# Time-mixing layer with a shared expert and routed experts over token sequences

A Trainium2 kernel in raw Bass, and a series of changes to it. Each change is traced through the code, then its result is given.

The kernel runs a time-mixing block and a shared expert over SEQS sequences in `first_pass`, then routed experts in `expert_tiles`, and joins the parts in `combine`. Each stage is a software pipeline: every engine runs its own `body(i, par)` through `steps`, with the first and last iterations unrolled and the middle ones in a `Fori` of pairs. A body calls work for several sequences at once, such as `i + 1`, `i - 2` and `i - 3`, and `inside` drops the calls whose sequence does not exist. Many buffers come in pairs chosen by the parity of the sequence or of q, and most float32 operands of the matmuls are split into a rounded high part and a low remainder. Within a stage, counting semaphores order the engines: an engine waits until a count shows that its input is written, or that the earlier readers of its output buffer are done.

## The inputs

The reference program's inputs, by name, type and shape:

~~~text
L0_attn_x: float32 [16, 512, 256]
L0_attn_Wk: float32 [256, 256]
L0_attn_Wv: float32 [256, 256]
L0_attn_Wr: float32 [256, 256]
L0_attn_Wo: float32 [256, 256]
L0_attn_spatial_decay: float32 [256]
L0_attn_spatial_first: float32 [256]
L0_attn_mix_k: float32 [256]
L0_attn_mix_v: float32 [256]
L0_attn_mix_r: float32 [256]
L0_ffn_gate_w: float32 [8, 256]
L0_ffn_gate_b: float32 [8]
L0_ffn_w1: float32 [8, 256, 256]
L0_ffn_b1: float32 [8, 256]
L0_ffn_w3: float32 [8, 256, 256]
L0_ffn_b3: float32 [8, 256]
L0_ffn_w2: float32 [8, 256, 256]
L0_ffn_b2: float32 [8, 256]
L0_ffn_ws1: float32 [512, 256]
L0_ffn_bs1: float32 [512]
L0_ffn_ws3: float32 [512, 256]
L0_ffn_bs3: float32 [512]
L0_ffn_ws2: float32 [256, 512]
L0_ffn_bs2: float32 [256]
~~~

## The kernel

This version passes the check below. Parts that the changes do not touch are left out, as marked.

~~~python
from contextlib import ExitStack
import concourse.bass as bass
from concourse import mybir
F32 = mybir.dt.float32
F32R = mybir.dt.float32r
ALU = mybir.AluOpType
ACT = mybir.ActivationFunctionType
P = 128
EPS = 1e-5
NOBODY = 1e9
def inside(s, n):
    return not isinstance(s, int) or 0 <= s < n
def wait(eng, sem, count):
    if not isinstance(count, int) or count > 0:
        eng.wait_ge(sem, count)
def hold(pool, scratch, held, step, *waits):
    for sem, count in waits:
        wait(pool, sem, count)
    wait(pool, held, step)
    pool.tensor_tensor(scratch[:, 0:1], scratch[:, 1:2], scratch[:, 1:2], ALU.add).then_inc(held, 1)
SCALES = 4
HALF, PER_ROW, EPSILON, MINUS_HALF = range(4)
# ... lines 23 to 26 left out
def layernorm_scales(pool, consts, stats, sums, half_diff, var, mean, rstd, ordered, s, ready, negative=False):
    pool.tensor_tensor(sums[:, :, :], stats[:, :, 1:3], stats[:, :, 4:6], ALU.add)
    pool.tensor_tensor(half_diff[:, :], stats[:, :, 1], stats[:, :, 4], ALU.subtract).then_inc(ordered, 1)
    pool.wait_ge(ordered, s * SCALES + 1)
    pool.tensor_tensor(mean[:, :], sums[:, :, 0], consts[:, MINUS_HALF if negative else HALF, :], ALU.mult)
# ... lines 32 to 40 left out
def landed(s, parity, dmas=1):
    return (s - parity + 2) * (8 * dmas)
def steps(eng, body, first, loop_first, loop_end, end):
    for i in range(first, loop_first):
        body(i, i % 2)
    with eng.Fori(loop_first // 2, loop_end // 2) as pair:
        body(pair * 2, 0)
        body(pair * 2 + 1, 1)
    for i in range(loop_end, end):
        body(i, i % 2)
def split_weights(nc, attn_w, mix, ffn_w, gate_w, w_hi, w_lo, wo_hi, wo_lo, w13, w2, gw):
    K, V, R = range(3)
    HERE, SHIFT, REST = range(3)
    CC, C = attn_w.shape[2:]
    W13 = w13["hi"].shape[1] * w13["hi"].shape[2] * w13["hi"].shape[3]
    with ExitStack() as ctx:
        def sb(name, shape, dt=F32):
            return ctx.enter_context(nc.sbuf_tensor(f"w_{name}", shape, dt))
        def sem(name):
            return ctx.enter_context(nc.semaphore(f"w_{name}"))
# ... lines 61 to 80 left out
        def _(sp):
            sp.dma_start(mix_c[:, :, :], mix).then_inc(mix_in, 16)
            sp.dma_start(w_raw[:, :, :, :], attn_w).then_inc(w_in, 16)
            sp.dma_start(ffn_raw[:, :], ffn_w).then_inc(ffn_in, 16)
            sp.dma_start(gw_raw[:, :, :], gate_w).then_inc(ffn_in, 16)
        @block.scalar
        def _(act):
            act.wait_ge(ffn_in, 32)
            act.activation(flat(w13["hi"][:, :, :, :]), ffn_raw[:, 0:W13], ACT.Copy).then_inc(ffn_hi_ready, 1)
            act.activation(flat(w2["hi"][:, :, :]), ffn_raw[:, W13:], ACT.Copy).then_inc(ffn_hi_ready, 1)
            act.activation(gw["hi"][:, :, :], gw_raw[:, :, :], ACT.Copy).then_inc(ffn_hi_ready, 1)
            act.wait_ge(mixed_ready, 1)
            act.activation(w_hi[:, :, :, :], w_mixed[:, :, :, :], ACT.Copy).then_inc(hi_ready, 1)
            act.activation(wo_hi[:, :, :], w_raw[:, 3, :, :], ACT.Copy).then_inc(hi_ready, 1)
        @block.gpsimd
        def _(pool):
            pool.wait_ge(ffn_hi_ready, 3)
            pool.tensor_tensor(flat(w2["lo"][:, :, :]), ffn_raw[:, W13:], words(flat(w2["hi"][:, :, :])), ALU.subtract)
            pool.tensor_tensor(gw["lo"][:, :, :], gw_raw[:, :, :], words(gw["hi"][:, :, :]), ALU.subtract)
# ... lines 100 to 118 left out
def first_pass(nc, x, attn_w, mix, decay, first, ident, tri, ones, ffn_w, shared_biases, gate_w, gate_b, rank_start,
               earlier, region_start, numbers, logits, rank, count, x1_dram, shared_y, slots_x):
    SEQS, T, C = x.shape
    SUBS = T // P
    ROW = slots_x.shape[1]
    CC = C // P
    SHIFTED = C // 4
    Q = shared_biases.shape[2]
    E = gate_w.shape[2]
    assert CC == 2 and SUBS == 4 and 2 * SHIFTED == P and T == 512 and SEQS % 2 == 0 and Q == 4
    K, V, R = range(3)
    HERE, SHIFT, REST = range(3)
    with ExitStack() as ctx:
        def sb(name, shape, dt=F32):
            return ctx.enter_context(nc.sbuf_tensor(f"f_{name}", shape, dt))
        def psum(name, shape):
            return ctx.enter_context(nc.psum_tensor(f"f_{name}", shape, F32))
        def sem(name):
            return ctx.enter_context(nc.semaphore(f"f_{name}"))
# ... lines 138 to 167 left out
        g = [sb(f"g{c}", [P, T]) for c in range(CC)]
        g_hi = sb("g_hi", [P, CC, T], F32R)
        g_lo = sb("g_lo", [P, CC, T], F32R)
        on = sb("on", [P, SUBS, C])
        x1 = [sb(f"x1{p}", [P, SUBS, C]) for p in range(2)]
        xf = [sb(f"xf{p}", [P, SUBS, ROW]) for p in range(2)]
        f_hi = [sb(f"f_hi{p}", [P, CC, T], F32R) for p in range(2)]
        f_lo = [sb(f"f_lo{p}", [P, CC, T], F32R) for p in range(2)]
        act_h = [sb(f"act_h{p}", [P, T]) for p in range(2)]
        h = [sb(f"h{p}", [P, T]) for p in range(2)]
        h_hi = sb("h_hi", [P, Q, T], F32R)
        h_lo = sb("h_lo", [P, Q, T], F32R)
        y = [sb(f"y{half}", [P, SUBS // 2, C]) for half in range(2)]
        tri_in = sb("tri_in", [P, P])
        ones_in = sb("ones_in", [P, P])
        tri_s = sb("tri", [P, P], F32R)
        ones_s = sb("ones", [P, P], F32R)
        gate_bias = sb("gate_bias", [P, E])
        start_s = sb("rank_start", [P, E])
# ... lines 187 to 199 left out
        scratch = sb("scratch", [P, 2])
        LN_X, LN_O, LN_X1 = range(3)
        stats = [[sb(f"stats{k}{p}", [P, SUBS, 6]) for p in range(2)] for k in range(3)]
        sums = [[sb(f"sums{k}{p}", [P, SUBS, 2]) for p in range(2)] for k in range(3)]
# ... lines 204 to 257 left out
        h_ready = sem("h_ready")
        hhi_ready = sem("hhi_ready")
        hlo_ready = sem("hlo_ready")
        y_done = sem("y_done")
        y_read = sem("y_read")
# ... lines 263 to 269 left out
        counts_read = sem("counts_read")
        placing = sem("placing")
        at_ready = sem("at_ready")
        scratch_ready = sem("scratch_ready")
        held = sem("held")
        sent = [sem(f"sent{p}") for p in range(2)]
        CONSTS = 11
        RANK_STEPS, PLACE_STEPS = 6, 3
        block = ctx.enter_context(nc.Block())
        LOOP = (4, SEQS - 2)
        END = SEQS + 3
        def by_tiles(rows):
            return rows.rearrange("(j p) c -> p j c", p=P)
        @block.sync
        def _(sp):
            sp.dma_start(eye[:, :], ident).then_inc(consts_in, 16)
            sp.dma_start(decay_c[:, :], decay).then_inc(consts_in, 16)
            sp.dma_start(first_c[:, :], first).then_inc(consts_in, 16)
            sp.dma_start(bias[:, :, :], shared_biases).then_inc(consts_in, 16)
            sp.dma_start(tri_in[:, :], tri).then_inc(consts_in, 16)
            sp.dma_start(ones_in[:, :], ones).then_inc(consts_in, 16)
            sp.dma_start(gate_bias[:, :], gate_b.to_broadcast([P, E])).then_inc(consts_in, 16)
            sp.dma_start(start_s[:, :], rank_start.to_broadcast([P, E])).then_inc(consts_in, 16)
            sp.dma_start(earlier_s[:, 0, :, :].rearrange("p a b -> p (a b)"), earlier.to_broadcast([P, E * E]))\
                .then_inc(consts_in, 16)
            sp.dma_start(count[:, :], region_start.to_broadcast([P, E])).then_inc(consts_in, 16)
            sp.dma_start(number_s[:, :], numbers).then_inc(consts_in, 16)
            def body(i, par):
                s = i - 3
                if inside(s, SEQS):
                    for half in range(2):
                        sp.wait_ge(y_read, 2 * s + half + 1)
                        at = (s * 2 + half) * (T // 2)
                        sp.dma_start(by_tiles(shared_y[bass.ds(at, T // 2), :]), y[half][:, :, :])\
                            .then_inc(y_stored[half], 16)
                n = i + 2
                if inside(n, SEQS):
                    wait(sp, xn_ready, n - 1)
                    sp.dma_start(x_in[par][:, :, :], by_tiles(x[n, :, :])).then_inc(x_loaded[par], 16)
                if inside(i, SEQS):
                    wait(sp, x1_ready, i - 1)
                    sp.dma_start(x_res[par][:, :, :], by_tiles(x[i, :, :])).then_inc(res_loaded[par], 16)
                s = i - 1
                if inside(s, SEQS):
                    sp.wait_ge(x1_ready, s + 1)
                    sp.dma_start(by_tiles(x1_dram[s, :, :]), x1[1 - par][:, :, :]).then_inc(x1_stored[1 - par], 16)
                s = i + 1
                if inside(s, SEQS):
                    for ready, z, zs in ((zhi_ready, z_hi[:, 0, :].bitcast(F32), zs_hi[:, :].bitcast(F32)),
                                         (zlo_ready, z_lo[:, 0, :].bitcast(F32), zs_lo[:, :].bitcast(F32))):
                        sp.wait_ge(ready, s + 1)
                        sp.dma_start(zs[0:SHIFTED, 1:T], z[0:SHIFTED, 0:T - 1]).then_inc(zs_ready, 16)
                        sp.dma_start(zs[SHIFTED:P, 0:T - 1], z[SHIFTED:P, 1:T]).then_inc(zs_ready, 16)
            steps(sp, body, -2, *LOOP, END)
            for p in range(2):
                sp.wait_ge(x1_stored[p], 16 * (SEQS // 2))
# ... lines 326 to 328 left out
        def _(pe):
# ... lines 330 to 419 left out
            def outer(s, half):
                if not inside(s, SEQS):
                    return
                if half == 0:
                    pe.wait_ge(hlo_ready, (s + 1) * Q)
                    pe.wait_ge(counts_read, min(s + 2, SEQS) if isinstance(s, int) else s + 2)
                else:
# ... lines 427 to 436 left out
            def body(i, par):
                kvr(i, 0)
                turn_xf(i - 2, par, 1)
                project(i - 1)
                route(i - 2, par)
                kvr(i, 1)
                count_tokens(i - 2)
                inner(i - 2, par, 0)
                outer(i - 3, 0)
                inner(i - 2, par, 1)
                outer(i - 3, 1)
                inner(i - 2, par, 2)
                turn(i + 1)
                inner(i - 2, par, 3)
                turn_xf(i - 1, 1 - par, 0)
            steps(pe, body, -1, *LOOP, END)
        @block.scalar
        def _(act):
            act.wait_ge(consts_in, 16 * CONSTS)
            act.activation(ew[:, :], decay_c[:, :], ACT.Exp, scale=1.0 / T).then_inc(ew_ready, 1)
            act.wait_ge(u_ready, 1)
            act.wait_ge(scratch_ready, 2)
            def exps(s, c):
                if not inside(s, SEQS):
                    return
                act.wait_ge(kvr_done, 2 * s + c + 1)
                wait(act, den_ready, 2 * s + c - 1)
                act.activation(ek[c][:, :], k_ps[:, :], ACT.Exp).then_inc(exps_ready, 1)
                act.activation(eku[c][:, :], k_ps[:, :], ACT.Exp, bias=u[:, c:c + 1]).then_inc(exps_ready, 1)
                act.activation(er[c][:, :], r_ps[:, :], ACT.Exp, scale=-1.0).then_inc(exps_ready, 1)
            def prepare(i, which, function):
                wait(act, warmed, 2 * (i + 1) + which)
                act.activation(warm[:, 1:2], warm[:, 0:1], function).then_inc(warmed, 1)
            def high(s):
# ... lines 471 to 474 left out
                if not isinstance(s, int) or s > 0:
                    act.wait_ge(zs_ready, 64 * s)
                act.activation(z_hi[:, :, :], turn_ps[:, :, :], ACT.Copy).then_inc(zhi_ready, 1)
            def g_high(s, c):
                if not inside(s, SEQS):
                    return
                act.wait_ge(g_ready, 2 * s + c + 1)
                wait(act, o_done, s)
                act.activation(g_hi[:, c, :], g[c][:, :], ACT.Copy).then_inc(ghi_ready, 1)
            def normalise_x1(s, p):
                if not inside(s, SEQS):
                    return
                act.wait_ge(offset_ready, s + 1)
                wait(act, sent[p], landed(s - 2, p, 2 * SUBS))
                wait(act, f_turned, 2 * s - 2)
                for j in range(SUBS):
                    last = act.activation(xf[p][:, j, 0:C], x1[p][:, j, :], ACT.Identity, bias=offset[p][:, j:j + 1],
                                          scale=rstd[LN_X1][p][:, j:j + 1])
                last.then_inc(xf_ready, 1)
            def f_high(s, p, c):
                if not inside(s, SEQS):
                    return
                act.wait_ge(f_turned, 2 * s + c + 1)
                wait(act, inner_done, (s - 1) * Q)
                wait(act, logits_done, s - 1)
                act.activation(f_hi[p][:, c, :], shared_ps[:, :], ACT.Copy).then_inc(fhi_ready, 1)
            def silu(s, q):
                if not inside(s, SEQS):
                    return
                act.wait_ge(inner_done, s * Q + q + 1)
                wait(act, h_ready, s * Q + q - 1)
                act.activation(act_h[q % 2][:, :], h1_ps[:, :], ACT.Silu, bias=bias[:, 0, q:q + 1])\
                    .then_inc(silu_ready, 1)
            def h_high(s, q):
                if not inside(s, SEQS):
                    return
                act.wait_ge(h_ready, s * Q + q + 1)
                wait(act, y_done, 2 * s)
                act.activation(h_hi[:, q, :], h[q % 2][:, :], ACT.Copy).then_inc(hhi_ready, 1)
            def read_y(s, half):
                if not inside(s, SEQS):
                    return
                act.wait_ge(y_done, 2 * s + half + 1)
                if not isinstance(s, int) or s > 0:
                    act.wait_ge(y_stored[half], 16 * s)
                act.activation(y[half][:, :, :], y_ps, ACT.Copy).then_inc(y_read, 1)
            def body(i, par):
                h_high(i - 3, 3)
                exps(i, 0)
                f_high(i - 2, par, 1)
                exps(i, 1)
                prepare(i, 0, ACT.Silu)
                silu(i - 2, 0)
                g_high(i, 0)
                read_y(i - 3, 0)
                silu(i - 2, 1)
                read_y(i - 3, 1)
                h_high(i - 2, 0)
                h_high(i - 2, 1)
                silu(i - 2, 2)
                high(i + 1)
                normalise_x1(i - 1, 1 - par)
                h_high(i - 2, 2)
                silu(i - 2, 3)
                prepare(i, 1, ACT.Exp)
                f_high(i - 1, 1 - par, 0)
                g_high(i, 1)
            steps(act, body, -1, *LOOP, END)
        @block.vector
        def _(dve):
            dve.memset(zs_hi[0:SHIFTED, 0:1].bitcast(F32), 0.0)
            dve.memset(zs_hi[SHIFTED:P, T - 1:T].bitcast(F32), 0.0)
            dve.memset(zs_lo[0:SHIFTED, 0:1].bitcast(F32), 0.0)
            dve.memset(zs_lo[SHIFTED:P, T - 1:T].bitcast(F32), 0.0)
            for c in range(CC):
# ... lines 550 to 575 left out
            def low(s):
                if inside(s, SEQS):
                    dve.wait_ge(zhi_ready, s + 1)
                    dve.tensor_tensor(z_lo[:, :, :], turn_ps[:, :, :], z_hi[:, :, :].bitcast(F32),
                                      ALU.subtract).then_inc(zlo_ready, 1)
            def scans(s, c):
                if not inside(s, SEQS):
                    return
                dve.wait_ge(exps_ready, 6 * s + 3 * c + 2)
                dve.tensor_tensor(ekv[c][:, :], ek[c][:, :], v_ps[:, :], ALU.mult).then_inc(ekv_ready, 1)
                dve.tensor_tensor(num[c][:, :], eku[c][:, :], v_ps[:, :], ALU.mult).then_inc(v_used, 1)
                wait(dve, bd_ready, 2 * s + c - 1)
                dve.tensor_tensor_scan(b_sum[c][:, 1:T + 1], ew[:, c:c + 1].to_broadcast([P, T]), ek[c][:, :],
                                       0.0, ALU.mult, ALU.add)
                dve.wait_ge(ekv_ready, 2 * s + c + 1)
                dve.tensor_tensor_scan(a_sum[c][:, 1:T + 1], ew[:, c:c + 1].to_broadcast([P, T]), ekv[c][:, :],
                                       0.0, ALU.mult, ALU.add).then_inc(scans_ready, 1)
            def denominator(s, c):
                if not inside(s, SEQS):
                    return
                dve.wait_ge(exps_ready, 6 * s + 3 * c + 3)
                dve.wait_ge(bd_ready, 2 * s + c + 1)
                dve.scalar_tensor_tensor(out=den[c][:, :], in0=er[c][:, :], scalar=1.0, in1=den[c][:, :],
                                         op0=ALU.add, op1=ALU.mult).then_inc(den_ready, 1)
            def invert(s, c, at):
                if not inside(s, SEQS):
                    return
                dve.wait_ge(den_ready, 2 * s + c + 1)
                dve.reciprocal(den[c][:, at], den[c][:, at]).then_inc(rec_ready, 1)
# ... lines 605 to 610 left out
            def moments_o(s, p):
                if inside(s, SEQS):
                    dve.wait_ge(o_done, s + 1)
                    moments(LN_O, s, p, o_ps)
            def normalise_o(s, p):
                if inside(s, SEQS):
                    wait(dve, x1_ready, s)
                    normalise(LN_O, s, p, on, o_ps).then_inc(on_ready, 1)
            def moments_x1(s, p):
                if inside(s, SEQS):
                    dve.wait_ge(x1_ready, s + 1)
                    moments(LN_X1, s, p, x1[p])
            def f_low(s, p, c):
                if inside(s, SEQS):
                    dve.wait_ge(fhi_ready, 2 * s + c + 1)
                    dve.tensor_tensor(f_lo[p][:, c, :], shared_ps[:, :], f_hi[p][:, c, :].bitcast(F32),
                                      ALU.subtract).then_inc(flo_ready, 1)
            def product(s, q):
                if not inside(s, SEQS):
                    return
                dve.wait_ge(silu_ready, s * Q + q + 1)
                wait(dve, hlo_ready, s * Q + q - 1)
                dve.scalar_tensor_tensor(out=h[q % 2][:, :], in0=h3_ps[:, :], scalar=bias[:, 1, q:q + 1],
                                         in1=act_h[q % 2][:, :], op0=ALU.add, op1=ALU.mult).then_inc(h_ready, 1)
            def by_rows(v, n):
                return v[:, None, :].to_broadcast([P, SUBS, n])
            def rank_experts(s):
                if not inside(s, SEQS):
                    return
                tiles = bass.ds(s * SUBS, SUBS)
                def then(ins, n):
                    ins.then_inc(ranking, 1)
# ... lines 643 to 651 left out
                then(dve.tensor_reduce(after_it[:, :, :], as_high[:, :, :, :].rearrange("p j a b -> p j b a"),
                                       mybir.AxisListType.X, ALU.add), 3)
                then(dve.tensor_tensor(before_it[:, :, :], before_it[:, :, :], after_it[:, :, :], ALU.subtract), 4)
                then(dve.tensor_tensor(rank_now[:, :, :], before_it[:, :, :], by_rows(start_s, E), ALU.add), 5)
                dve.tensor_scalar(mask[:, :, :], rank_now[:, :, :], 2.0, None, ALU.is_lt).then_inc(mask_ready, 1)
# ... lines 657 to 671 left out
                for k in range(2):
                    last = dve.tensor_reduce(slot[k][:, :], picked[k][:, :, :], mybir.AxisListType.X, ALU.add)
                then(last, 3)
                wait(dve, sent[p], landed(s - 2, p, 2 * SUBS))
                for k in range(2):
                    dve.tensor_copy(at[p][k][:, :], slot[k][:, :])
                dve.tensor_copy(xf[p][:, :, C + 1], slot[0][:, :])
                dve.tensor_copy(xf[p][:, :, C], number_s[:, bass.ds(s * SUBS, SUBS)]).then_inc(at_ready, 1)
            def body(i, par):
                product(i - 3, 3)
                moments_x(i + 1, 1 - par)
                f_low(i - 2, par, 1)
                scans(i, 0)
                rank_experts(i - 2)
                moments_o(i - 1, 1 - par)
                denominator(i, 0)
                invert(i, 0, slice(0, T))
                gate(i, 0, 1)
                place(i - 2, par)
                product(i - 2, 0)
                normalise_o(i - 1, 1 - par)
                normalise_x(i + 1, 1 - par)
                scans(i, 1)
                moments_x1(i - 1, 1 - par)
                product(i - 2, 1)
                denominator(i, 1)
                invert(i, 1, slice(0, T // 2))
                product(i - 2, 2)
                low(i + 1)
                invert(i, 1, slice(T // 2, T))
                gate(i, 1, 3)
                f_low(i - 1, 1 - par, 0)
            steps(dve, body, -1, *LOOP, END)
        @block.gpsimd
        def _(pool):
# ... lines 707 to 710 left out
            pool.wait_ge(scratch_ready, 1)
            def inverse_std(k, s, p):
                if not inside(s, SEQS):
                    return
                pool.wait_ge(stats_ready[k], s + 1)
                if k == LN_X1:
                    wait(pool, xf_ready, s - 1)
                layernorm_scales(pool, scale_c, stats[k][p], sums[k][p], half_diff[k][p], var[k][p], mean[k][p],
                                 rstd[k][p], scales_ordered[k], s, rstd_ready[k], negative=(k == LN_X1))
                if k == LN_X1:
                    pool.wait_ge(rstd_ready[k], s + 1)
                    pool.tensor_tensor(offset[p][:, :], mean[k][p][:, :], rstd[k][p][:, :], ALU.mult)\
                        .then_inc(offset_ready, 1)
# ... lines 724 to 730 left out
            def g_low(s, c):
                if not inside(s, SEQS):
                    return
                pool.wait_ge(ghi_ready, 2 * s + c + 1)
                pool.tensor_tensor(g_lo[:, c, :], g[c][:, :], g_hi[:, c, :].bitcast(F32), ALU.subtract)\
                    .then_inc(glo_ready, 1)
            def add_x(s, p):
                if not inside(s, SEQS):
                    return
                pool.wait_ge(on_ready, s + 1)
                pool.wait_ge(res_loaded[p], landed(s, p))
                wait(pool, x1_stored[p], landed(s - 2, p))
                wait(pool, xf_ready, s - 1)
                pool.tensor_tensor(x1[p][:, :, :], on[:, :, :], x_res[p][:, :, :], ALU.add).then_inc(x1_ready, 1)
            def h_low(s, q):
                if not inside(s, SEQS):
                    return
                pool.wait_ge(hhi_ready, s * Q + q + 1)
                pool.tensor_tensor(h_lo[:, q, :], h[q % 2][:, :], h_hi[:, q, :].bitcast(F32), ALU.subtract)\
                    .then_inc(hlo_ready, 1)
            def send(s, p, k, tiles):
                if not inside(s, SEQS):
                    return
                for j in tiles:
                    pool.indirect_dma_start(out=slots_x[:, :],
                                            out_offset=bass.IndirectOffsetOnAxis(ap=at[p][k][:, j:j + 1], axis=0),
                                            in_=xf[p][:, j, :], in_offset=None).then_inc(sent[p], 16)
            def body(i, par):
                h_low(i - 3, 3)
                send(i - 3, 1 - par, 1, (0, 1, 2, 3))
                running_sums(i, 0)
                inverse_std(LN_O, i - 1, 1 - par)
                inverse_std(LN_X, i + 1, 1 - par)
                add_x(i - 1, 1 - par)
                if inside(i - 2, SEQS):
                    hold(pool, scratch, held, i - 2, (at_ready, i - 1))
                send(i - 2, par, 0, (0, 1))
                running_sums(i, 1)
                inverse_std(LN_X1, i - 1, 1 - par)
                h_low(i - 2, 0)
                h_low(i - 2, 1)
                g_low(i, 0)
                send(i - 2, par, 0, (2, 3))
                h_low(i - 2, 2)
                g_low(i, 1)
            steps(pool, body, -1, *LOOP, END)
def expert_tiles(nc, tiles, parts, slots, dst, weights, biases, ident, own_rows, tile_of, logits, rank, gates):
    C = dst.shape[1]
    ROW = slots.shape[1]
    CC, SUBS = C // P, 4
    T = SUBS * P
    INNER = parts * P
    W13, W2 = 2 * CC * INNER, parts * C
    E = biases.shape[0]
    with ExitStack() as ctx:
        def sb(label, shape, dt=F32):
            return ctx.enter_context(nc.sbuf_tensor(f"e_{label}", shape, dt))
        def psum(label, shape):
            return ctx.enter_context(nc.psum_tensor(f"e_{label}", shape, F32))
        def sem(label):
            return ctx.enter_context(nc.semaphore(f"e_{label}"))
# ... lines 792 to 806 left out
        NT = logits.shape[1]
# ... lines 808 to 849 left out
        LOOP = (4, tiles - tiles % 2 - 2)
# ... lines 851 to 856 left out
            def body(i, par):
                n = i + 2
                if inside(n, tiles):
                    at = sp.value_load(tile_of["slot"][0:1, bass.ds(n, 1)], min_val=0, max_val=slots.shape[0] - T)
                    wait(sp, turned, n - 1)
                    wait(sp, rows_read, n - 1)
                    sp.dma_start(x_in[par][:, :, :], slots[bass.ds(at, T), :].rearrange("(j p) c -> p j c", p=P))\
                        .then_inc(x_loaded[par], 16)
                    e = sp.value_load(tile_of["expert"][0:1, bass.ds(n, 1)], min_val=0, max_val=E - 1)
                    wait(sp, w2_split, n - 1)
                    sp.dma_start(w_raw[par][:, :], weights[:, bass.ds(e * (W13 + W2), W13 + W2)])\
                        .then_inc(w_loaded[par], 16)
                n = i + 1
                if inside(n, tiles):
                    p = 1 - par
                    e = sp.value_load(tile_of["expert"][0:1, bass.ds(n, 1)], min_val=0, max_val=E - 1)
                    wait(sp, h_ready, (n - 1) * parts)
                    sp.dma_start(bias[p][:, :, :], biases[bass.ds(e, 1), :, :, :]
                                 .rearrange("a p b c -> p (a b) c")).then_inc(bias_loaded[p], 16)
# ... lines 876 to 879 left out
        def _(pe):
# ... lines 881 to 907 left out
            def outer(s, p):
                if not inside(s, tiles):
                    return
                pe.wait_ge(hlo_ready, (s + 1) * parts)
                wait(pe, y_read, s)
                pe.wait_ge(w2_split, s + 1)
# ... lines 914 to 921 left out
            def body(i, par):
                inner(i, par, 0)
                turn(i + 1, 1 - par)
                outer(i - 1, 1 - par)
                for q in range(1, parts):
                    inner(i, par, q)
# ... lines 928 to 931 left out
        def _(act):
            def high_w13(s, p):
# ... lines 934 to 936 left out
                wait(act, h13_done, (s - 1) * parts)
                act.activation(flat(w13_hi[p][:, :, :, :]), w_raw[p][:, 0:W13], ACT.Copy).then_inc(w13_high, 1)
            def high_w2(s, p):
                if not inside(s, tiles):
                    return
                wait(act, y_done, s - 1)
                act.activation(flat(w2_hi[p][:, :, :]), w_raw[p][:, W13:W13 + W2], ACT.Copy).then_inc(w2_high, 1)
            def high(s, p):
                if not inside(s, tiles):
                    return
                act.wait_ge(turned, s + 1)
                wait(act, h13_done, (s - 1) * parts)
                act.activation(z_hi[p][:, :, :], turn_ps[:, :, :], ACT.Copy).then_inc(zhi_ready, 1)
            def silu(s, p, q):
                if not inside(s, tiles):
                    return
                act.wait_ge(h13_done, s * parts + q + 1)
                act.wait_ge(bias_loaded[p], landed(s, p))
                wait(act, h_ready, s * parts + q - 1)
                act.activation(act_h[q % 2][:, :], h1_ps[q % 2][:, :], ACT.Silu, bias=bias[p][:, 0, q:q + 1])\
                    .then_inc(silu_ready, 1)
            def h_high(s, p, q):
                if not inside(s, tiles):
                    return
                act.wait_ge(h_ready, s * parts + q + 1)
                wait(act, y_done, s - 1)
                act.activation(h_hi[p][:, q, :], h[q % 2][:, :], ACT.Copy).then_inc(hhi_ready, 1)
            def body(i, par):
                if isinstance(i, int) and i == 1:
                    act.wait_ge(shifted_ready, 2)
                    act.activation(prob[:, :, :], prob[:, :, :], ACT.Exp).then_inc(exp_ready, 1)
                high_w13(i + 1, 1 - par)
                silu(i, par, 0)
                high(i + 1, 1 - par)
                for q in range(1, parts):
                    h_high(i, par, q - 1)
                    if q == 1:
                        high_w2(i + 1, 1 - par)
                    silu(i, par, q)
                h_high(i, par, parts - 1)
            steps(act, body, -1, *LOOP, tiles)
        @block.vector
        def _(dve):
# ... lines 980 to 985 left out
            def low_w13(s, p):
# ... lines 987 to 989 left out
                dve.tensor_tensor(flat(w13_lo[p][:, :, :, :]), w_raw[p][:, 0:W13],
                                  words(flat(w13_hi[p][:, :, :, :])), ALU.subtract).then_inc(w13_split, 1)
            def low_w2(s, p):
                if not inside(s, tiles):
                    return
                dve.wait_ge(w2_high, s + 1)
                dve.tensor_tensor(flat(w2_lo[p][:, :, :]), w_raw[p][:, W13:W13 + W2],
                                  words(flat(w2_hi[p][:, :, :])), ALU.subtract).then_inc(w2_split, 1)
            def product(s, p, q):
                if not inside(s, tiles):
                    return
                dve.wait_ge(silu_ready, s * parts + q + 1)
                wait(dve, hlo_ready, s * parts + q - 1)
                dve.scalar_tensor_tensor(out=h[q % 2][:, :], in0=h3_ps[q % 2][:, :], scalar=bias[p][:, 1, q:q + 1],
                                         in1=act_h[q % 2][:, :], op0=ALU.add, op1=ALU.mult).then_inc(h_ready, 1)
            def read_y(s, p):
                if inside(s, tiles):
                    dve.wait_ge(y_done, s + 1)
                    wait(dve, y_stored[p], landed(s - 2, p, SUBS))
                    dve.tensor_copy(y[p][:, :, :], y_ps[:, :, :]).then_inc(y_read, 1)
# ... lines 1010 to 1027 left out
            def shift_logits():
                dve.tensor_reduce(top[:, :], logits[:, :, :], mybir.AxisListType.X, ALU.max).then_inc(shifted_ready, 1)
                dve.wait_ge(shifted_ready, 1)
                dve.tensor_tensor(prob[:, :, :], logits[:, :, :], top[:, :, None].to_broadcast([P, NT, E]),
                                  ALU.subtract).then_inc(shifted_ready, 1)
            def read_rows(s, p):
                if not inside(s, tiles):
# ... lines 1035 to 1049 left out
            def body(i, par):
                product(i, par, 0)
                read_rows(i + 1, 1 - par)
                low_w13(i + 1, 1 - par)
                low(i + 1, 1 - par)
                read_y(i - 1, 1 - par)
                low_w2(i + 1, 1 - par)
                keep_rows(i, par)
                for q in range(1, parts):
                    product(i, par, q)
                if isinstance(i, int) and i == 0:
                    shift_logits()
                if isinstance(i, int) and i == 2:
                    make_gates()
            steps(dve, body, -1, *LOOP, tiles + 1)
        @block.gpsimd
        def _(pool):
            def h_low(s, p, q):
                if not inside(s, tiles):
                    return
                pool.wait_ge(hhi_ready, s * parts + q + 1)
                pool.tensor_tensor(h_lo[p][:, q, :], h[q % 2][:, :], words(h_hi[p][:, q, :]), ALU.subtract)\
                    .then_inc(hlo_ready, 1)
            def send(s, p):
                if not inside(s, tiles):
                    return
                hold(pool, scratch, held, s, (y_read, s + 1), (rows_kept, s + 1))
                for j in range(SUBS):
                    pool.indirect_dma_start(out=dst[:, :], out_offset=bass.IndirectOffsetOnAxis(ap=row_at[p][:, j:j + 1], axis=0),
                                            in_=y[p][:, j, :], in_offset=None, bounds_check=dst.shape[0] - 1,
                                            oob_is_err=False).then_inc(y_stored[p], 16)
            pool.memset(scratch[:, :], 0.0).then_inc(scratch_ready, 1)
            pool.wait_ge(scratch_ready, 1)
            def body(i, par):
                for q in range(parts):
                    h_low(i, par, q)
                send(i - 1, 1 - par)
            steps(pool, body, 0, *LOOP, tiles + 1)
def close_routing(nc, count, tile_of, limits, region_start, tile_slots, SLOT_TILE, slots_x):
    E = count.shape[1]
    TILES = tile_of["expert"].shape[1]
    STEPS = limits.shape[1]
    ROW = slots_x.shape[1]
    REGION = slots_x.shape[0] // (E + 1)
    with ExitStack() as ctx:
        def sb(label, shape, dt=F32):
            return ctx.enter_context(nc.sbuf_tensor(f"r_{label}", shape, dt))
        def sem(label):
            return ctx.enter_context(nc.semaphore(f"r_{label}"))
# ... lines 1099 to 1135 left out
        def _(pool):
            pool.memset(nobody[:, :, 0:ROW - 2], 0.0).then_inc(nobody_ready, 1)
            pool.memset(nobody[:, :, ROW - 2:ROW], NOBODY).then_inc(nobody_ready, 1)
# ... lines 1139 to 1171 left out
def combine(nc, x1_dram, shared, expert_y, gates, out_biases, ident, out):
    C = x1_dram.shape[1]
    SUBS = 4
    T = SUBS * P
    tiles = x1_dram.shape[0] // T
    G = gates["all"].shape[2]
    with ExitStack() as ctx:
        def sb(label, shape, dt=F32):
            return ctx.enter_context(nc.sbuf_tensor(f"c_{label}", shape, dt))
        def sem(label):
            return ctx.enter_context(nc.semaphore(f"c_{label}"))
# ... lines 1183 to 1200 left out
        gt_ps = [ctx.enter_context(nc.psum_tensor(f"c_gt_ps{p}", [P, T], F32)) for p in range(2)]
        b_ps = [ctx.enter_context(nc.psum_tensor(f"c_b_ps{p}", [P, SUBS, C], F32)) for p in range(2)]
# ... lines 1203 to 1221 left out
        LOOP = (4, tiles - 2)
        def rows(dram, i):
            return dram[bass.ds(i * T, T), :].rearrange("(j p) c -> p j c", p=P)
# ... lines 1225 to 1228 left out
            def body(i, par):
                if inside(i, tiles):
                    wait(sp, sum_1, i - 1)
                    sp.dma_start(ys[par][:, :, :], rows(shared, i)).then_inc(loaded[par], 16)
                    sp.dma_start(ye[par][:, :, :, :], expert_y[bass.ds(i * (2 * T), 2 * T), :]
                                 .rearrange("(j p k) c -> p j k c", p=P, k=2)).then_inc(loaded[par], 16)
# ... lines 1235 to 1238 left out
        def _(pe):
            pe.wait_ge(consts_in, 32)
            def turn(s, p):
                if not inside(s, tiles):
                    return
                pe.wait_ge(at_ready, s + 1)
                wait(pe, gt_ready, s - 1)
                for j in range(SUBS):
                    last = pe.transpose(gt_ps[p][0:G, j * P:(j + 1) * P], gates["now"][p][:, j, :], eye[:, :])
                last.then_inc(gt_turned, 1)
            def bias(s, p):
                if not inside(s, tiles):
                    return
                pe.wait_ge(gt_ready, s + 1)
                wait(pe, sum_b, s - 1)
                for j in range(SUBS):
                    last = pe.matmul(b_ps[p][:, j, :], gt[p][:, j * P:(j + 1) * P], b_out[:, :],
                                     start=True, stop=True)
                last.then_inc(b_done, 1)
            def body(i, par):
                turn(i, par)
                bias(i, par)
            steps(pe, body, 0, *LOOP, tiles)
        @block.scalar
        def _(act):
            def body(i, par):
                n = i + 1
                if inside(n, tiles):
                    act.wait_ge(gt_turned, n + 1)
                    wait(act, b_done, n - 1)
                    act.activation(gt[1 - par][:, :], gt_ps[1 - par][0:G, :], ACT.Copy).then_inc(gt_ready, 1)
                if inside(i, tiles):
                    wait(act, res_ready, i - 1)
                    act.dma_start(x1[par][:, :, :], rows(x1_dram, i)).then_inc(x1_loaded[par], 16)
                s = i - 1
                if inside(s, tiles):
                    act.wait_ge(offset_ready, s + 1)
                    wait(act, res_ready, s - 1)
                    for j in range(SUBS):
                        last = act.activation(normal[1 - par][:, j, :], acc[1 - par][:, j, :], ACT.Identity,
                                              bias=offset[1 - par][:, j:j + 1], scale=rstd[1 - par][:, j:j + 1])
                    last.then_inc(normed, 1)
                s = i - 2
                if inside(s, tiles):
                    act.wait_ge(res_ready, s + 1)
                    act.dma_start(rows(out, s), res[par][:, :, :]).then_inc(stored[par], 16)
            steps(act, body, -1, *LOOP, tiles + 2)
        @block.vector
        def _(dve):
            def fetch(s, p):
                if not inside(s, tiles):
                    return
                wait(dve, gt_turned, s - 1)
                for k in range(2):
                    dve.tensor_copy(gate_now[p][:, k, :], gates[k][:, bass.ds(s * SUBS, SUBS)])
                dve.tensor_copy(gates["now"][p][:, :, :], gates["all"][:, bass.ds(s * SUBS, SUBS), :])\
                    .then_inc(at_ready, 1)
            def add(s, p):
                if not inside(s, tiles):
                    return
                dve.wait_ge(b_done, s + 1)
                dve.wait_ge(loaded[p], landed(s, p, 2))
                wait(dve, normed, s - 1)
# ... lines 1302 to 1314 left out
            def body(i, par):
                fetch(i + 1, 1 - par)
                add(i, par)
            steps(dve, body, -1, *LOOP, tiles)
        @block.gpsimd
        def _(pool):
            scale_constants(pool, scale_c, C, scale_c_ready)
            def inverse_std(s, p):
                if not inside(s, tiles):
                    return
                pool.wait_ge(stats_ready, s + 1)
                layernorm_scales(pool, scale_c, stats[p], sums[p], half_diff[p], var[p], mean[p], rstd[p],
                                 scales_ordered, s, rstd_ready, negative=True)
                pool.wait_ge(rstd_ready, s + 1)
                wait(pool, normed, s - 1)
                pool.tensor_tensor(offset[p][:, :], mean[p][:, :], rstd[p][:, :], ALU.mult).then_inc(offset_ready, 1)
# ... lines 1331 to 1337 left out
            def body(i, par):
                inverse_std(i, par)
                add_x1(i - 1, 1 - par)
            steps(pool, body, 0, *LOOP, tiles + 1)
SLOT_TILE = 512
def sandwich(nc, x, attn_w, mix, decay, first, ident, tri, ones, limits, rank_start, earlier, region_start, tile_slots, own_rows,
             ffn_w, expert_biases, shared_biases, gate_w, gate_b, out_biases, numbers, out):
    B, T, C = x.shape
    TOKENS = B * T
    E = gate_w.shape[2]
    EXPERTS_W = 6 * C * (C // P) // 2
    TILES = (2 * TOKENS + E * (SLOT_TILE - 1)) // SLOT_TILE
    assert TILES == tile_slots.shape[1]
    COLS = ffn_w.shape[1]
    x1_dram = nc.dram_tensor("x1_dram", (B, T, C), F32, kind="Internal").ap()
    slots_x = nc.dram_tensor("slots_x", ((E + 1) * (TOKENS + SLOT_TILE), C + 2), F32, kind="Internal").ap()
    expert_y = nc.dram_tensor("expert_y", (2 * TOKENS, C), F32, kind="Internal").ap()
    shared_y = nc.dram_tensor("shared_y", (TOKENS, C), F32, kind="Internal").ap()
    tokens = "b t c -> (b t) c"
    with ExitStack() as ctx:
        def sb(label, shape, dt=F32):
            return ctx.enter_context(nc.sbuf_tensor(label, shape, dt))
        NT = TOKENS // P
# ... lines 1361 to 1376 left out
def kernel(**inputs):
# ... lines 1378 to 1418 left out
    for name in arrays:
        a = arrays[name] = _np.ascontiguousarray(arrays[name])
        args[name] = nc.dram_tensor(name, a.shape, _mybir.dt.from_np(a.dtype), kind="ExternalInput").ap()
    args["out"] = nc.dram_tensor("out", arrays["x"].shape, _mybir.dt.float32, kind="ExternalOutput").ap()
# ... lines 1423 to 1426 left out
~~~

## The check

Each version is built for the chip and then run in the instruction-level simulator with its race detector on. The run must end, and the outputs must be finite and agree with the reference within bounds. A version can fail by a data race (a PSUM bank conflict among them), a semaphore race, a deadlock, NaN or inf, wrong values, a read of memory that it has not written, or a refusal by the build. The simulator fills memory that was never written with NaN and refuses most reads of bytes that still belong to an earlier tile.

## Change 1, to the kernel above

This one passes the check and is taken as given; some later changes start from it.

~~~diff
--- before.py
+++ after.py
@@ -174,7 +174,7 @@
         f_hi = [sb(f"f_hi{p}", [P, CC, T], F32R) for p in range(2)]
         f_lo = [sb(f"f_lo{p}", [P, CC, T], F32R) for p in range(2)]
         act_h = [sb(f"act_h{p}", [P, T]) for p in range(2)]
-        h = [sb(f"h{p}", [P, T]) for p in range(2)]
+        h = [sb(f"h{q}", [P, T]) for q in range(Q)]
         h_hi = sb("h_hi", [P, Q, T], F32R)
         h_lo = sb("h_lo", [P, Q, T], F32R)
         y = [sb(f"y{half}", [P, SUBS // 2, C]) for half in range(2)]
@@ -629,8 +629,8 @@
                 if not inside(s, SEQS):
                     return
                 dve.wait_ge(silu_ready, s * Q + q + 1)
-                wait(dve, hlo_ready, s * Q + q - 1)
-                dve.scalar_tensor_tensor(out=h[q % 2][:, :], in0=h3_ps[:, :], scalar=bias[:, 1, q:q + 1],
+                wait(dve, hlo_ready, (s - 1) * Q + q + 1)
+                dve.scalar_tensor_tensor(out=h[q][:, :], in0=h3_ps[:, :], scalar=bias[:, 1, q:q + 1],
                                          in1=act_h[q % 2][:, :], op0=ALU.add, op1=ALU.mult).then_inc(h_ready, 1)
             def by_rows(v, n):
                 return v[:, None, :].to_broadcast([P, SUBS, n])
@@ -688,10 +688,10 @@
                 invert(i, 0, slice(0, T))
                 gate(i, 0, 1)
                 place(i - 2, par)
+                normalise_o(i - 1, 1 - par)
                 product(i - 2, 0)
-                normalise_o(i - 1, 1 - par)
+                scans(i, 1)
                 normalise_x(i + 1, 1 - par)
-                scans(i, 1)
                 moments_x1(i - 1, 1 - par)
                 product(i - 2, 1)
                 denominator(i, 1)
@@ -746,7 +746,7 @@
                 if not inside(s, SEQS):
                     return
                 pool.wait_ge(hhi_ready, s * Q + q + 1)
-                pool.tensor_tensor(h_lo[:, q, :], h[q % 2][:, :], h_hi[:, q, :].bitcast(F32), ALU.subtract)\
+                pool.tensor_tensor(h_lo[:, q, :], h[q][:, :], h_hi[:, q, :].bitcast(F32), ALU.subtract)\
                     .then_inc(hlo_ready, 1)
             def send(s, p, k, tiles):
                 if not inside(s, SEQS):
~~~

## Change 2, on top of change 1

~~~diff
--- before.py
+++ after.py
@@ -630,7 +630,7 @@
                     return
                 dve.wait_ge(silu_ready, s * Q + q + 1)
                 wait(dve, hlo_ready, (s - 1) * Q + q + 1)
-                dve.scalar_tensor_tensor(out=h[q][:, :], in0=h3_ps[:, :], scalar=bias[:, 1, q:q + 1],
+                dve.scalar_tensor_tensor(out=h[q % 2][:, :], in0=h3_ps[:, :], scalar=bias[:, 1, q:q + 1],
                                          in1=act_h[q % 2][:, :], op0=ALU.add, op1=ALU.mult).then_inc(h_ready, 1)
             def by_rows(v, n):
                 return v[:, None, :].to_broadcast([P, SUBS, n])
@@ -746,7 +746,7 @@
                 if not inside(s, SEQS):
                     return
                 pool.wait_ge(hhi_ready, s * Q + q + 1)
-                pool.tensor_tensor(h_lo[:, q, :], h[q][:, :], h_hi[:, q, :].bitcast(F32), ALU.subtract)\
+                pool.tensor_tensor(h_lo[:, q, :], h[q % 2][:, :], h_hi[:, q, :].bitcast(F32), ALU.subtract)\
                     .then_inc(hlo_ready, 1)
             def send(s, p, k, tiles):
                 if not inside(s, SEQS):
~~~

The change makes product write and h_low read h[q % 2] instead of h[q], leaving product's hlo_ready wait and the four allocated h buffers as they are. Two things are to be checked: whether product, h_high and h_low name the same h buffer for each q, and whether product's wait on hlo_ready covers the reads of h[q % 2] made for the q two steps earlier.

`product` writes `h[q % 2]`, `h_low` reads `h[q % 2]`, and `h_high` reads `h[q % 2]` already in the version it starts from. For q = 0 and 2 all three use `h[0]`, for q = 1 and 3 all use `h[1]`; two of the four allocated buffers stay idle. The names agree.

Each buffer is now reused two steps of q later. Before `product(0, 2)` overwrites `h[0]`, both readers of q = 0 have to be done. `h_high(0, 0)` is done: `product(0, 2)` waits for `silu_ready` of 3, and `silu(0, 2)` follows `h_high(0, 0)` on ScalarE, whose queue is strict FIFO by the Trainium skill's page on PSUM.

`h_low(0, 0)` runs on Pool, and its end is `hlo_ready` of 1. The wait asks for `(s - 1) * Q + q + 1`, here -1, and `wait` emits nothing for a count that is not above 0. `silu(0, 2)` waits on `inner_done` and `h_ready`, neither of which that subtraction raises. The vector engine can overwrite `h[0]` while Pool still reads it.

Verdict: it fails with a data race.

Result: the version failed with a data race.

~~~text
RaceCondition: Single-core race (core 0)
WRITE(f_h0) without proper synchronization with prior op READ(f_h0) which is Pool instruction #109, but this WRITE is only synchronized with Pool instructions through #98.
Prior Instruction I-4351 :  PL TensorTensor wait:S[f_hhi_ready]>=1 out=[dt.float32r@f_h_lo_set:[[2048, 128], [1, 512]]] in=[dt.float32@f_h0_set:[[512, 128], [1, 512]], dt.float32@f_h_hi_set:[[2048, 128], [1, 512]]] op=AluOpType.subtract  update:S[f_hlo_ready]++1
[cut]
~~~

## Change 3, on top of change 1

~~~diff
--- before.py
+++ after.py
@@ -510,7 +510,7 @@
                     return
                 act.wait_ge(h_ready, s * Q + q + 1)
                 wait(act, y_done, 2 * s)
-                act.activation(h_hi[:, q, :], h[q % 2][:, :], ACT.Copy).then_inc(hhi_ready, 1)
+                act.activation(h_hi[:, q, :], h[q][:, :], ACT.Copy).then_inc(hhi_ready, 1)
             def read_y(s, half):
                 if not inside(s, SEQS):
                     return
~~~

The change makes h_high in first_pass read h[q] where it read h[q % 2]. Two things are to be checked: whether product, h_high and h_low all name the same h buffer for every q, and whether product's wait on hlo_ready for (s - 1) * Q + q + 1 covers both reads of h[q] from the previous sequence before it is overwritten.

`product(s, q)` writes `h[q]` and raises `h_ready` to `s * Q + q + 1`. `h_high` waits for that count and now reads `h[q]`; `h_low` waits for the same count of `hhi_ready` and reads `h[q]`. All three bodies call q = 3 of the older sequence first and then 0, 1 and 2, so each count stands for one (s, q) and one buffer. For q = 2 all use `h[2]`, and `h_lo[:, 2, :]` is the remainder of the values rounded into `h_hi[:, 2, :]`.

`product(s, q)` waits for `hlo_ready` of `(s - 1) * Q + q + 1`. GpSimdE's queue is strict FIFO by the Trainium skill's page on PSUM, so that count means that `h_low(s - 1, q)` has completed. It had itself waited for `h_high(s - 1, q)`, so both reads are over. For s = 1, q = 2 the count is 3.

In sequence 0 the counts run from -3 to 0, no wait is emitted, and each buffer is written for the first time. `h_low(s - 1, q)` is called one iteration before `product(s, q)`, and the change touches no wait of the version it starts from, which runs to its end, so the wait can be met.

Verdict: it passes the check.

Result: the version passed the check.

## Change 4, to the kernel above

~~~diff
--- before.py
+++ after.py
@@ -276,8 +276,8 @@
         CONSTS = 11
         RANK_STEPS, PLACE_STEPS = 6, 3
         block = ctx.enter_context(nc.Block())
-        LOOP = (4, SEQS - 2)
-        END = SEQS + 3
+        LOOP = (6, SEQS - 2)
+        END = SEQS + 4
         def by_tiles(rows):
             return rows.rearrange("(j p) c -> p j c", p=P)
         @block.sync
@@ -295,7 +295,7 @@
             sp.dma_start(count[:, :], region_start.to_broadcast([P, E])).then_inc(consts_in, 16)
             sp.dma_start(number_s[:, :], numbers).then_inc(consts_in, 16)
             def body(i, par):
-                s = i - 3
+                s = i - 4
                 if inside(s, SEQS):
                     for half in range(2):
                         sp.wait_ge(y_read, 2 * s + half + 1)
~~~

The change starts first_pass's steady loop at 6, extends END to SEQS + 4, and has the sync engine store y for sequence i - 4 instead of i - 3. Two things are to be checked: whether read_y's wait on y_stored[half] can always be met by the later store without a cycle of waits, and whether every engine's sequence indices stay in range and complete under the new LOOP and END.

`read_y(s, half)` runs in scalar iteration s + 3 and, for s above 0, waits for `y_stored[half]` of `16 * s`, hence for the store of sequence s - 1. With `s = i - 4` that store opens sync iteration s + 3. It waits for `y_read` of 2(s - 1) + half + 1, raised in scalar iteration s + 2. Before it, sync iteration s + 2 waits for `xn_ready` of s + 3, `x1_ready` of s + 2, and `zhi_ready` and `zlo_ready` of s + 4. `normalise_x(s + 2)`, `add_x(s + 1)`, `high(s + 3)` and `low(s + 3)` are all called in iteration s + 2 or earlier. Every chain leads backwards.

The last iteration is SEQS + 3, where `i - 4` is SEQS - 1, so the final store is made. The other engines' oldest index there, `i - 3`, is SEQS, and `inside` drops it. `prepare` still runs; it waits for `warmed` of 2(SEQS + 4), two from each of SEQS + 4 earlier iterations.

In the `Fori`, i runs from 6 to SEQS - 3, so `i - 4` is at least 2 and `i + 2` at most SEQS - 1.

Verdict: it passes the check.

Result: the version passed the check.

## Change 5, to the kernel above

~~~diff
--- before.py
+++ after.py
@@ -1262,11 +1262,10 @@
         @block.scalar
         def _(act):
             def body(i, par):
-                n = i + 1
-                if inside(n, tiles):
-                    act.wait_ge(gt_turned, n + 1)
-                    wait(act, b_done, n - 1)
-                    act.activation(gt[1 - par][:, :], gt_ps[1 - par][0:G, :], ACT.Copy).then_inc(gt_ready, 1)
+                if inside(i, tiles):
+                    act.wait_ge(gt_turned, i + 1)
+                    wait(act, b_done, i - 1)
+                    act.activation(gt[par][:, :], gt_ps[par][0:G, :], ACT.Copy).then_inc(gt_ready, 1)
                 if inside(i, tiles):
                     wait(act, res_ready, i - 1)
                     act.dma_start(x1[par][:, :, :], rows(x1_dram, i)).then_inc(x1_loaded[par], 16)
@@ -1282,7 +1281,7 @@
                 if inside(s, tiles):
                     act.wait_ge(res_ready, s + 1)
                     act.dma_start(rows(out, s), res[par][:, :, :]).then_inc(stored[par], 16)
-            steps(act, body, -1, *LOOP, tiles + 2)
+            steps(act, body, 0, *LOOP, tiles + 2)
         @block.vector
         def _(dve):
             def fetch(s, p):
~~~

The change makes combine's scalar engine copy gt_ps to gt for tile i instead of tile i + 1, and starts its steps at 0. Two things are to be checked: whether the later gt_ready increment leaves turn, bias, add and the scalar engine's own waits free of a cycle, and whether gt[par] and gt_ps[par] are the buffers that turn and bias use for tile i.

`turn(i, par)` waits for `at_ready` of i + 1, from `fetch(i)` in vector iteration i - 1, and for `gt_ready` of i - 1. The copy of tile i waits for `gt_turned` of i + 1 from that `turn` and for `b_done` of i - 1 from `bias(i - 2)`. `bias(i)` needs `gt_ready` of i + 1 from that copy, and `add(i)` needs `b_done` of i + 1. Ahead of the copy stands scalar iteration i - 1, which asks for `offset_ready` of i - 1 and `res_ready` of i - 2. Those counts belong to tiles i - 2 and i - 3, so no wait leads to a later copy.

The tensor engine calls `turn(i, par)` and `bias(i, par)`, which write `gt_ps[par]` and read `gt[par]`; the copy names the same par. `b_done` of i - 1 shows that `gt[par]` has been read for tile i - 2, and `gt_ready` of i - 1 shows that `gt_ps[par]` has been copied.

In the version above, iteration -1 held only the copy of tile 0. Starting at 0 still copies tiles 0 to tiles - 1, one `gt_ready` each.

Verdict: it passes the check.

Result: the version passed the check.

## Change 6, on top of change 3

~~~diff
--- before.py
+++ after.py
@@ -746,7 +746,7 @@
                 if not inside(s, SEQS):
                     return
                 pool.wait_ge(hhi_ready, s * Q + q + 1)
-                pool.tensor_tensor(h_lo[:, q, :], h[q][:, :], h_hi[:, q, :].bitcast(F32), ALU.subtract)\
+                pool.tensor_tensor(h_lo[:, q, :], h[q % 2][:, :], h_hi[:, q, :].bitcast(F32), ALU.subtract)\
                     .then_inc(hlo_ready, 1)
             def send(s, p, k, tiles):
                 if not inside(s, SEQS):
@@ -756,8 +756,9 @@
                                             out_offset=bass.IndirectOffsetOnAxis(ap=at[p][k][:, j:j + 1], axis=0),
                                             in_=xf[p][:, j, :], in_offset=None).then_inc(sent[p], 16)
             def body(i, par):
-                h_low(i - 3, 3)
-                send(i - 3, 1 - par, 1, (0, 1, 2, 3))
+                h_low(i - 4, 3)
+                send(i - 4, par, 1, (0, 1, 2, 3))
+                inverse_std(LN_X1, i - 2, par)
                 running_sums(i, 0)
                 inverse_std(LN_O, i - 1, 1 - par)
                 inverse_std(LN_X, i + 1, 1 - par)
~~~

The change makes h_low read h[q % 2], delays the pool's h_low for q = 3 and its second send by one iteration, and adds an inverse_std(LN_X1, i - 2, par) call. Two things are to be checked: whether h_low reads the h buffer that product wrote for that q, and whether the pool body runs each h_low, send and inverse_std once per sequence, in the order the semaphore counts assume.

`product` writes `h[q]` and `h_high` reads `h[q]`, while `h_low` now reads `h[q % 2]`. For q = 2 it subtracts `h_hi[:, 2, :]` from `h[0]`, the product of q = 0, which is a wrong remainder.

The Pool body now calls `inverse_std(LN_X1, ...)` twice, with `i - 2` near its top and `i - 1` further down. Sequence 0 passes through it in iteration 1 and again in iteration 2. The repeat rewrites `sums` of `LN_X1`, and then `pool.wait_ge(ordered, s * SCALES + 1)` asks for 1, a count standing since iteration 1. The `mean` multiplication thus reads `sums` with no wait on the new write.

That pair recomputes equal numbers, so this race alone need not change a value. The repeat also lifts `offset_ready` to 2, which releases `normalise_x1(1, 1)` early.

The repeat precedes `h_low(0, 2)` in iteration 2, so it is met first. Later, `i - 4` ends at SEQS - 2, and the last sequence misses `h_low` for q = 3 and its second `send`.

Verdict: it fails with a data race.

Result: the version failed with a data race.

~~~text
RaceCondition: Single-core race (core 0)
READ(f_sums20) without proper synchronization with prior op WRITE(f_sums20) which is Pool instruction #73, but this READ is only synchronized with Pool instructions through #70.
Prior Instruction I-4288 :  PL TensorTensor wait:S[f_stats_ready2]>=1 out=[dt.float32@f_sums20_set:[[8, 128], [1, 8]]] in=[dt.float32@f_stats20_set+1:[[24, 128], [6, 4], [1, 2]], dt.float32@f_stats20_set+4:[[24, 128], [6, 4], [1, 2]]] op=AluOpType.add 
Current Instruction I-4291 :  PL TensorTensor wait:S[f_scales_ordered2]>=1 out=[dt.float32@f_mean20_set:[[4, 128], [1, 4]]] in=[dt.float32@f_sums20_set:[[8, 128], [2, 4]], dt.float32@f_scale_c_set+12:[[16, 128], [1, 4]]] op=AluOpType.mult 
~~~
